# A change to a kernel

A Trainium2 kernel in Tile for eight cores. Each change is traced through the code before it is run; then its result is given, and at the end why.

## The inputs

From the reference program:

~~~python
kernel_name = 'mk_conv_attn_hybrid_d2_conv_nchw256_r2_97eb2b'
~~~

The reference program's inputs, by name, type and shape, before any split over the cores:

~~~text
x: bfloat16 [16, 128, 32, 32]
L0_conv_gamma: bfloat16 [128]
L0_conv_beta: bfloat16 [128]
L0_conv_run_mean: bfloat16 [128]
L0_conv_run_var: bfloat16 [128]
L0_conv_qkv_w: bfloat16 [384, 128]
L0_conv_qkv_b: bfloat16 [384]
L0_conv_out_w: bfloat16 [128, 128]
L0_conv_out_b: bfloat16 [128]
L1_attn_kln_weight: bfloat16 [8, 1, 16]
L1_attn_kln_bias: bfloat16 [8, 1, 16]
L1_attn_vln_weight: bfloat16 [8, 1, 16]
L1_attn_vln_bias: bfloat16 [8, 1, 16]
L1_ffn_gate_w: bfloat16 [128, 8]
L1_ffn_gate_b: bfloat16 [8]
L1_ffn_W1: bfloat16 [8, 128, 256]
L1_ffn_b1: bfloat16 [8, 256]
L1_ffn_W2: bfloat16 [8, 256, 128]
L1_ffn_b2: bfloat16 [8, 128]
~~~

## The kernel

This version passes the check below. Lines that stand in the diff are not repeated here, as marked.

~~~python
import concourse.tile as tile
from concourse import mybir, bass
from concourse.masks import make_identity
F32 = mybir.dt.float32
BF = mybir.dt.bfloat16
I32 = mybir.dt.int32
AF = mybir.ActivationFunctionType
# ... lines 8 to 13 stand in the diff
def kernel(tc, ins, outs):
    nc = tc.nc
    x = ins["x"]
    out = outs[0]
    from contextlib import ExitStack
    with ExitStack() as ctx:
# ... lines 20 to 82 stand in the diff
            a = wk.tile(shape, F32, name=nm + "a")
            nc.vector.tensor_scalar(out=sh[:], in0=v.bitcast(I32), scalar1=1, scalar2=None, op0=ALU.logical_shift_right)
            nc.vector.tensor_scalar(out=h[:], in0=v, scalar1=-0.5, scalar2=None, op0=ALU.mult)
            nc.vector.tensor_scalar(out=y.bitcast(I32), in0=sh[:], scalar1=-1.0, scalar2=1597463007.0, op0=ALU.mult, op1=ALU.add)
            for _ in range(2):
                nc.vector.tensor_tensor(out=a[:], in0=y, in1=y, op=ALU.mult)
# ... lines 89 to 146 stand in the diff
            nc.gpsimd.memset(bm[:], 1.0)
            nc.gpsimd.affine_select(out=bm[:], in_=bm[:], compare_op=ALU.is_ge, fill=0.0, base=0,
# ... lines 149 to 182 stand in the diff
            nc.vector.scalar_tensor_tensor(out=t2[:], in0=BVb[:], scalar=1.0 / 1024.0, in1=bmf, op0=ALU.mult, op1=ALU.mult)
            nc.vector.tensor_scalar(out=kWV[:], in0=t1[:], scalar1=kwc, scalar2=None, op0=ALU.mult)
# ... lines 185 to 203 stand in the diff
        C0 = cst.tile([128, 128], F32, name="C0")
        AV = {}
        def attn(b):
            steps = [(qh, kt, p) for qh in range(2) for kt in range(8) for p in range(2)]
            St = {}
            def smm(i):
                qh, kt, p = steps[i]
# ... lines 211 to 218 stand in the diff
            acc = None
            for i, (qh, kt, p) in enumerate(steps):
                if kt == 0 and p == 0:
                    acc = [pA.tile([128, 4, 2, 33], F32, name=f"acc{q}", tag=f"acc{q}") for q in range(2)]
                PT = ptp.tile([128, 2, 512], BF, name="PT")
                nc.scalar.activation(PT[:], St.pop(i)[:], AF.Exp, scale=SCALE)
                if i + 2 < len(steps):
                    smm(i + 2)
                for j in range(2):
                    for qt in range(4):
                        nc.tensor.matmul(acc[p][:, qt, j, :], PT[:, j, qt * 128:(qt + 1) * 128], VA[b][:, kt, 2 * p + j, :],
                                         start=(kt == 0 and j == 0 and qt == 0), stop=(kt == 7), skip_group_check=True)
                if kt == 7:
                    if p == 0:
                        av = wk.tile([128, 4, 4, 32], BF, name="av")
                        AV[b, qh] = av
                    rc = wk.tile([128, 4, 2, 1], F32, name="rc")
                    nc.vector.reciprocal(out=rc[:], in_=acc[p][:, :, :, 32:33])
# ... lines 237 to 286 stand in the diff
            nc.gpsimd.tensor_copy(out=RR[b][:, g * 4:(g + 1) * 4], in_=rs[:, 32:36])
            yield
            sd = wk.tile([128, 36], F32, name="sd")
            nc.vector.tensor_tensor(out=sd[:], in0=rs[:], in1=vv[:], op=ALU.mult)
            nc.vector.scalar_tensor_tensor(out=sd[:, 0:32].rearrange("p (k h) -> p k h", k=4),
                                           in0=sd[:, 32:36].unsqueeze(2).to_broadcast([128, 4, 8]), scalar=1e-5,
# ... lines 293 to 308 stand in the diff
            a2 = wk.tile([128, 128], F32, name="a2")
            a3 = wk.tile([128, 128], F32, name="a3")
            sdc = wk.tile([128, 1], F32, name="sdc")
            nc.vector.tensor_copy(out=sdc[:], in_=G[:, 128:129])
            nc.vector.tensor_tensor(out=a1[:], in0=G[:, 0:128], in1=kWV[:], op=ALU.mult)
            nc.vector.scalar_tensor_tensor(out=a2[:], in0=kBV[:], scalar=sdc[:, 0:1], in1=C0[:], op0=ALU.mult, op1=ALU.add)
            nc.vector.tensor_tensor(out=a3[:], in0=Sb[:], in1=bWV[:], op=ALU.mult)
            nc.vector.tensor_tensor(out=a1[:], in0=a1[:], in1=a2[:], op=ALU.add)
            Mb = wk.tile([128, 128], BF, name="Mb")
            nc.vector.tensor_tensor(out=Mb[:], in0=a1[:], in1=a3[:], op=ALU.add)
            yield
# ... lines 320 to 328 stand in the diff
            if g == 0:
                T2B[b] = big.tile([128, 8, 128], BF, name="T2B")
# ... lines 331 to 352 stand in the diff
                nc.vector.bn_aggr(out=mv[:, i, :], in_=st[:, i, :])
            nc.gpsimd.tensor_copy(out=T2B[b][:, g * 4:(g + 1) * 4, :], in_=t2[:])
            vv = wk.tile([128, 4], F32, name="vv2")
            nc.vector.tensor_scalar(out=vv[:], in0=mv[:, :, 1], scalar1=1e-5, scalar2=None, op0=ALU.add)
            r = wk.tile([128, 4], F32, name="r2")
            yield
            rsqrt(r[:], vv[:], [128, 4], "p2")
            u2 = wk.tile([128, 4, 128], BF, name="u2")
            for i in range(4):
                nc.vector.tensor_scalar(out=u2[:, i, :], in0=t2[:, i, :], scalar1=mv[:, i, 0:1], scalar2=r[:, i:i + 1], op0=ALU.subtract, op1=ALU.mult)
            yield
            up = mtile(BF, 512)
            for i in range(4):
                nc.tensor.transpose(up[:, i * 128:(i + 1) * 128], u2[:, i, :], idb[:])
            nc.vector.tensor_copy(out=U2T[b][:, g * 512:(g + 1) * 512], in_=up[:])
            yield
            lp = mtile(F32, 32)
# ... lines 370 to 405 stand in the diff
            nc.vector.reciprocal(out=ex[:], in_=ex[:])
            nc.vector.scalar_tensor_tensor(out=ex[:], in0=th[:], scalar=1.0, in1=ex[:], op0=ALU.add, op1=ALU.mult)
# ... lines 408 to 414 stand in the diff
            cp = mtile(BF, 512)
            for i in range(4):
                nc.tensor.transpose(cp[0:8, i * 128:(i + 1) * 128], cw[:, i, :], idb[:])
# ... lines 418 to 467 stand in the diff
        def drive(main, bg, per):
            n = 0.0
            for _ in main:
                n += per
                while n >= 1:
                    n -= 1
                    next(bg, None)
# ... lines 475 to 483 stand in the diff
        drain(bg)
        drive(a0, p1(0, 0), 0.5)
        a1 = attn(1)
        bg = chain(p1(0, 1), kv(0), p2(0, 0), p2(0, 1))
# ... lines 488 to 498 stand in the diff
~~~

## The check

Each version is built for the chip and then run in the instruction-level simulator with its race detector on. The run must end, and the outputs must be finite and agree with the reference within bounds. A version can fail by a data race, a semaphore race, a deadlock, NaN or inf, wrong values, a read of memory that it has not written, or a refusal by the build. The simulator fills memory that was never written with NaN and refuses most reads of bytes that still belong to an earlier tile. Tile gives a tile its slot at its first write; tiles of one tag take their slots in the order in which the code first writes them, while other ready work may be reordered; a deadlock over slots is found when the kernel is built.

## Change 1, to the kernel above

~~~diff
--- before.py
+++ after.py
@@ -8,6 +8,7 @@
 ALU = mybir.AluOpType
 AX = mybir.AxisListType
 NB = 2
+MANUAL = {mybir.EngineType.PE, mybir.EngineType.Activation, mybir.EngineType.DVE, mybir.EngineType.SP}
 SCALE = 1.0 / (128.0 ** 0.5)
 def input_shard_spec():
     return {"x": (("core_a", "core_b", "hbm"), None, None, None)}
@@ -20,63 +21,69 @@
         cst = ctx.enter_context(tc.tile_pool(name="cst", bufs=1))
         big = ctx.enter_context(tc.tile_pool(name="big", bufs=2))
         wk = ctx.enter_context(tc.tile_pool(name="wk", bufs=2))
-        ptp = ctx.enter_context(tc.tile_pool(name="ptp", bufs=8))
+        ptp = ctx.enter_context(tc.tile_pool(name="ptp", bufs=5))
         pS = ctx.enter_context(tc.tile_pool(name="pS", bufs=2, space=bass.MemoryType.PSUM))
         pA = ctx.enter_context(tc.tile_pool(name="pA", bufs=1, space=bass.MemoryType.PSUM))
+        snd = ctx.enter_context(tc.tile_pool(name="snd", bufs=1))
         dram = ctx.enter_context(tc.tile_pool(name="dram", bufs=2, space=bass.MemoryType.DRAM))
         pM = ctx.enter_context(tc.tile_pool(name="pM", bufs=2, space=bass.MemoryType.PSUM))
+        if MANUAL:
+            ctx.enter_context(tc.manual_schedule(engines=MANUAL))
         def mtile(dt, n):
             return pM.tile([128, n], dt, name="m", tag="m")
-        idf = cst.tile([128, 128], F32, name="idf")
-        make_identity(nc, idf[:])
-        idb = cst.tile([128, 128], BF, name="idb")
-        nc.vector.tensor_copy(out=idb[:], in_=idf[:])
-        ones = cst.tile([128, 128], BF, name="ones")
-        nc.vector.memset(ones[:], 1.0)
-        VR = cst.tile([32, 128], BF, name="VR")
-        nc.vector.memset(VR[:], 0.0)
-        epsc = cst.tile([128, 1], F32, name="epsc")
-        nc.vector.memset(epsc[:], 1e-5)
+        bnp = cst.tile([128, 2], BF, name="bnp")
         Wn = cst.tile([128, 3, 128], BF, name="Wn")
         X = cst.tile([128, NB, 1024], BF, name="X")
-        bnp = cst.tile([128, 4], BF, name="bnp")
+        V1 = cst.tile([5, 128], BF, name="V1")
+        V2 = cst.tile([19, 128], BF, name="V2")
         xv = x[:, :, :, :].rearrange("b c h w -> c b (h w)")
         def colap(name):
             return ins[name][:].rearrange("(c o) -> c o", o=1)
+        def row(tl, r, name):
+            nc.sync.dma_start(out=tl[r:r + 1, :], in_=ins[name][:].rearrange("(o c) -> o c", o=1))
         with nc.allow_non_contiguous_dma(reason="per-channel parameters"):
-            nc.sync.dma_start(out=bnp[:, 3:4], in_=colap("L0_conv_run_var"))
-            nc.scalar.dma_start(out=Wn[:], in_=ins["L0_conv_qkv_w"][:, :].rearrange("(j p) c -> p j c", p=128))
-            nc.sync.dma_start(out=bnp[:, 0:1], in_=colap("L0_conv_gamma"))
-            nc.scalar.dma_start(out=X[:, 0, 0:512], in_=xv[:, 0, 0:512])
-            nc.sync.dma_start(out=X[:, 0, 512:1024], in_=xv[:, 0, 512:1024])
-            nc.sync.dma_start(out=bnp[:, 1:2], in_=colap("L0_conv_beta"))
-            nc.scalar.dma_start(out=bnp[:, 2:3], in_=colap("L0_conv_run_mean"))
-        def row(name, r):
-            nc.sync.dma_start(out=VR[r:r + 1, :], in_=ins[name][:].rearrange("(o c) -> o c", o=1))
+            nc.sync.dma_start(out=bnp[:, 0:1], in_=colap("L0_conv_run_var"))
+            nc.scalar.dma_start(out=bnp[:, 1:2], in_=colap("L0_conv_gamma"))
+        nc.sync.dma_start(out=Wn[:], in_=ins["L0_conv_qkv_w"][:, :].rearrange("(j p) c -> p j c", p=128))
+        nc.scalar.dma_start(out=X[:, 0, 0:512], in_=xv[:, 0, 0:512])
+        row(V1, 0, "L0_conv_run_mean")
+        row(V1, 1, "L0_conv_beta")
         nc.sync.dma_start(
-            out=VR[9:12, :].rearrange("t (h d) -> t h d", h=4),
+            out=V1[2:5, :].rearrange("t (h d) -> t h d", h=4),
             in_=ins["L0_conv_qkv_b"][:].rearrange("(h t d) -> t h d", h=4, t=3))
-        row("L0_conv_out_b", 4)
-        for nm, r in (("L1_attn_kln_weight", 5), ("L1_attn_kln_bias", 6)):
-            nc.sync.dma_start(out=VR[r:r + 1, :], in_=ins[nm][:, :, :].rearrange("h o d -> o (h d)"))
-        nc.sync.dma_start(out=VR[12:28, :], in_=ins["L1_ffn_b1"][:, :].rearrange("e (c p) -> (e c) p", p=128))
+        nc.sync.dma_start(out=X[:, 0, 512:1024], in_=xv[:, 0, 512:1024])
+        idb = cst.tile([128, 128], BF, name="idb")
+        make_identity(nc, idb[:])
+        ones = cst.tile([128, 128], BF, name="ones")
+        epsc = cst.tile([128, 1], F32, name="epsc")
+        nc.vector.memset(epsc[:], 1e-5)
+        nc.vector.memset(ones[:], 1.0)
+        QZ = {}
+        for b in range(NB):
+            QZ[b] = big.tile([128, 4, 1024], BF, name="QZ")
+            nc.gpsimd.memset(QZ[b][:], 0.0)
+        row(V2, 0, "L0_conv_out_b")
+        for nm, r in (("L1_attn_kln_weight", 1), ("L1_attn_kln_bias", 2)):
+            nc.sync.dma_start(out=V2[r:r + 1, :], in_=ins[nm][:, :, :].rearrange("h o d -> o (h d)"))
+        nc.sync.dma_start(out=V2[3:19, :], in_=ins["L1_ffn_b1"][:, :].rearrange("e (c p) -> (e c) p", p=128))
         nc.sync.dma_start(out=X[:, 1, :], in_=xv[:, 1, :])
         OWn = cst.tile([128, 128], BF, name="OWn")
-        nc.sync.dma_start(out=OWn[:], in_=ins["L0_conv_out_w"][:, :])
         WVb = cst.tile([128, 128], BF, name="WVb")
-        nc.sync.dma_start(out=WVb[:], in_=ins["L1_attn_vln_weight"][:, :, :].rearrange("h o d -> o (h d)").to_broadcast([128, 128]))
         BVb = cst.tile([128, 128], BF, name="BVb")
-        nc.sync.dma_start(out=BVb[:], in_=ins["L1_attn_vln_bias"][:, :, :].rearrange("h o d -> o (h d)").to_broadcast([128, 128]))
         GW = cst.tile([128, 8], BF, name="GW")
-        nc.sync.dma_start(out=GW[:], in_=ins["L1_ffn_gate_w"][:, :])
         GBb = cst.tile([128, 8], BF, name="GBb")
-        nc.sync.dma_start(out=GBb[:], in_=ins["L1_ffn_gate_b"][:].rearrange("(o c) -> o c", o=1).to_broadcast([128, 8]))
         B2 = cst.tile([8, 128], BF, name="B2")
-        nc.sync.dma_start(out=B2[:], in_=ins["L1_ffn_b2"][:, :])
         W1 = cst.tile([128, 8, 256], BF, name="W1")
-        nc.sync.dma_start(out=W1[:], in_=ins["L1_ffn_W1"][:, :, :].rearrange("e d h -> d e h"))
         W2 = cst.tile([128, 8, 2, 128], BF, name="W2")
-        nc.sync.dma_start(out=W2[:], in_=ins["L1_ffn_W2"][:, :, :].rearrange("e (c p) d -> p e c d", p=128))
+        def late_loads():
+            nc.sync.dma_start(out=OWn[:], in_=ins["L0_conv_out_w"][:, :])
+            nc.sync.dma_start(out=WVb[:], in_=ins["L1_attn_vln_weight"][:, :, :].rearrange("h o d -> o (h d)").to_broadcast([128, 128]))
+            nc.sync.dma_start(out=BVb[:], in_=ins["L1_attn_vln_bias"][:, :, :].rearrange("h o d -> o (h d)").to_broadcast([128, 128]))
+            nc.sync.dma_start(out=GW[:], in_=ins["L1_ffn_gate_w"][:, :])
+            nc.sync.dma_start(out=GBb[:], in_=ins["L1_ffn_gate_b"][:].rearrange("(o c) -> o c", o=1).to_broadcast([128, 8]))
+            nc.sync.dma_start(out=B2[:], in_=ins["L1_ffn_b2"][:, :])
+            nc.sync.dma_start(out=W1[:], in_=ins["L1_ffn_W1"][:, :, :].rearrange("e d h -> d e h"))
+            nc.sync.dma_start(out=W2[:], in_=ins["L1_ffn_W2"][:, :, :].rearrange("e (c p) d -> p e c d", p=128))
         def rsqrt(y, v, shape, nm):
             sh = wk.tile(shape, I32, name=nm + "s")
             h = wk.tile(shape, F32, name=nm + "h")
@@ -89,58 +96,99 @@
                 nc.vector.tensor_tensor(out=a[:], in0=a[:], in1=h[:], op=ALU.mult)
                 nc.vector.scalar_tensor_tensor(out=y, in0=a[:], scalar=1.5, in1=y, op0=ALU.add, op1=ALU.mult)
         sdv = cst.tile([128, 1], F32, name="sdv")
-        nc.scalar.activation(sdv[:], bnp[:, 3:4], AF.Sqrt, bias=epsc[:, 0:1])
+        warm = cst.tile([128, 1], F32, name="warm")
+        nc.scalar.activation(warm[:], epsc[:], AF.Sqrt)
+        nc.scalar.activation(sdv[:], bnp[:, 0:1], AF.Sqrt, bias=epsc[:, 0:1])
+        nc.scalar.activation(warm[:], epsc[:], AF.Exp)
         nc.vector.reciprocal(out=sdv[:], in_=sdv[:])
         sg = cst.tile([128, 1], F32, name="sg")
-        nc.vector.tensor_tensor(out=sg[:], in0=sdv[:], in1=bnp[:, 0:1], op=ALU.mult)
-        tb0 = cst.tile([128, 1], F32, name="tb0")
-        nc.vector.tensor_tensor(out=tb0[:], in0=sg[:], in1=bnp[:, 2:3], op=ALU.mult)
-        tb = cst.tile([128, 1], BF, name="tb")
-        nc.vector.tensor_tensor(out=tb[:], in0=bnp[:, 1:2], in1=tb0[:], op=ALU.subtract)
+        nc.vector.tensor_tensor(out=sg[:], in0=sdv[:], in1=bnp[:, 1:2], op=ALU.mult)
         wps = mtile(BF, 384)
         for j in range(3):
             nc.tensor.transpose(wps[:, j * 128:(j + 1) * 128], Wn[:, j, :], idb[:])
         wview = wps[:].rearrange("c (h t d) -> c t h d", h=4, t=3)
         WTs = cst.tile([128, 3, 128], BF, name="WTs")
         WTu = cst.tile([128, 3, 128], BF, name="WTu")
-        for t in (0, 2):
-            nc.vector.tensor_copy(out=WTu[:, t, :].rearrange("c (h d) -> c h d", h=4), in_=wview[:, t])
-        for t in (1, 0, 2):
+        for t in (1, 0):
             nc.vector.tensor_scalar(out=WTs[:, t, :].rearrange("c (h d) -> c h d", h=4), in0=wview[:, t], scalar1=sg[:, 0:1], scalar2=None, op0=ALU.mult)
-        vps = mtile(BF, 32)
-        nc.tensor.transpose(vps[:], VR[:], idb[0:32, 0:32])
-        cols = cst.tile([128, 32], F32, name="cols")
-        nc.vector.tensor_copy(out=cols[:], in_=vps[:])
-        bps = mtile(F32, 4)
-        for t in (0, 2):
-            nc.tensor.matmul(bps[:, t:t + 1], WTu[:, t, :], tb[:], start=True, stop=True)
+        nc.vector.tensor_copy(out=WTu[:, 0, :].rearrange("c (h d) -> c h d", h=4), in_=wview[:, 0])
         bq = cst.tile([128, 3], F32, name="bq")
-        for t in (0, 2):
-            nc.vector.tensor_tensor(out=bq[:, t:t + 1], in0=bps[:, t:t + 1], in1=cols[:, 9 + t:10 + t], op=ALU.add)
+        cols = cst.tile([128, 5], F32, name="cols")
+        cols2 = cst.tile([128, 19], F32, name="cols2")
         QT, KT, VA = {}, {}, {}
-        def qkv(b):
+        def kmm(b, ck):
+            p = mtile(F32, 512)
+            nc.tensor.matmul(p[:], WTs[:, 1, :], X[:, b, ck * 512:(ck + 1) * 512], start=True, stop=True)
+            return p
+        def qkv_tiles(b):
             QT[b] = big.tile([128, 1024], BF, name="QT")
             KT[b] = big.tile([128, 1024], BF, name="KT")
             VA[b] = big.tile([128, 8, 4, 33], BF, name="VA")
             nc.gpsimd.memset(VA[b][:, :, :, 32:33], 1.0)
-            def kq(t, ck):
-                p = mtile(F32, 512)
-                nc.tensor.matmul(p[:], WTs[:, t, :], X[:, b, ck * 512:(ck + 1) * 512], start=True, stop=True)
-                if t == 1:
-                    nc.vector.tensor_copy(out=KT[b][:, ck * 512:(ck + 1) * 512], in_=p[:])
-                elif b == 0:
-                    nc.scalar.activation(QT[b][:, ck * 512:(ck + 1) * 512], p[:], AF.Identity, bias=bq[:, 0:1])
-                else:
-                    nc.vector.tensor_scalar(out=QT[b][:, ck * 512:(ck + 1) * 512], in0=p[:], scalar1=bq[:, 0:1], scalar2=None, op0=ALU.add)
-            def vv(g):
-                p = mtile(F32, 512)
-                for i in range(4):
-                    kt = g * 4 + i
-                    nc.tensor.matmul(p[:, i * 128:(i + 1) * 128], X[:, b, kt * 128:(kt + 1) * 128], WTs[:, 2, :], start=True, stop=True)
-                nc.vector.tensor_copy(out=VA[b][:, g * 4:(g + 1) * 4, :, 0:32],
-                                      in_=p[:].rearrange("p (k h d) -> p k h d", k=4, h=4))
-            for f, a in ((kq, (1, 0)), (kq, (0, 0)), (vv, (0,)), (kq, (1, 1)), (vv, (1,)), (kq, (0, 1))):
-                f(*a)
+        def kev(b, ck, p):
+            nc.vector.tensor_copy(out=KT[b][:, ck * 512:(ck + 1) * 512], in_=p[:])
+        def qmm(b, ck):
+            p = mtile(F32, 512)
+            nc.tensor.matmul(p[:], WTs[:, 0, :], X[:, b, ck * 512:(ck + 1) * 512], start=True, stop=True)
+            return p
+        def qev(b, ck, p, act):
+            c = slice(ck * 512, (ck + 1) * 512)
+            if act:
+                nc.scalar.activation(QT[b][:, c], p[:], AF.Identity, bias=bq[:, 0:1])
+            else:
+                nc.vector.tensor_scalar(out=QT[b][:, c], in0=p[:], scalar1=bq[:, 0:1], scalar2=None, op0=ALU.add)
+            for h in range(4):
+                nc.sync.dma_start(out=QZ[b][32 * h:32 * h + 32, h, c], in_=QT[b][32 * h:32 * h + 32, c])
+        def vv_(b, g):
+            p = mtile(F32, 512)
+            for i in range(4):
+                kt = g * 4 + i
+                nc.tensor.matmul(p[:, i * 128:(i + 1) * 128], X[:, b, kt * 128:(kt + 1) * 128], WTs[:, 2, :], start=True, stop=True)
+            nc.vector.tensor_copy(out=VA[b][:, g * 4:(g + 1) * 4, :, 0:32],
+                                  in_=p[:].rearrange("p (k h d) -> p k h d", k=4, h=4))
+        qkv_tiles(0)
+        kp = kmm(0, 0)
+        nc.scalar.activation(KT[0][:, 0:128], kp[:, 0:128], AF.Identity)
+        vps = pA.tile([128, 8], BF, name="vps", tag="acc0")
+        nc.tensor.transpose(vps[:, 0:5], V1[:], idb[0:5, 0:5])
+        nc.vector.tensor_copy(out=cols[:], in_=vps[:, 0:5])
+        tb0 = cst.tile([128, 1], F32, name="tb0")
+        nc.vector.tensor_tensor(out=tb0[:], in0=sg[:], in1=cols[:, 0:1], op=ALU.mult)
+        tb = cst.tile([128, 1], BF, name="tb")
+        nc.vector.tensor_tensor(out=tb[:], in0=cols[:, 1:2], in1=tb0[:], op=ALU.subtract)
+        bps = pA.tile([128, 4], F32, name="bps", tag="acc1")
+        nc.tensor.matmul(bps[:, 0:1], WTu[:, 0, :], tb[:], start=True, stop=True)
+        nc.vector.tensor_tensor(out=bq[:, 0:1], in0=bps[:, 0:1], in1=cols[:, 2:3], op=ALU.add)
+        nc.scalar.activation(KT[0][:, 128:512], kp[:, 128:512], AF.Identity)
+        for t, dst in ((2, WTs), (2, WTu)):
+            if dst is WTs:
+                nc.vector.tensor_scalar(out=dst[:, t, :].rearrange("c (h d) -> c h d", h=4), in0=wview[:, t], scalar1=sg[:, 0:1], scalar2=None, op0=ALU.mult)
+            else:
+                nc.vector.tensor_copy(out=dst[:, t, :].rearrange("c (h d) -> c h d", h=4), in_=wview[:, t])
+        qp = qmm(0, 0)
+        qev(0, 0, qp, True)
+        late_loads()
+        def qkv_rest0():
+            vv_(0, 0)
+            yield
+            kp = kmm(0, 1)
+            kev(0, 1, kp)
+            yield
+            vv_(0, 1)
+            yield
+            qp = qmm(0, 1)
+            qev(0, 1, qp, False)
+            yield
+        def qkv1():
+            qkv_tiles(1)
+            for ck in range(2):
+                kp = kmm(1, ck)
+                yield
+                kev(1, ck, kp)
+                qp = qmm(1, ck)
+                yield
+                qev(1, ck, qp, False)
+                vv_(1, ck)
                 yield
         K = {}
         def consts():
@@ -149,34 +197,32 @@
                                     pattern=[[-16, 8], [0, 16]], channel_multiplier=1)
             nc.gpsimd.affine_select(out=bm[:], in_=bm[:], compare_op=ALU.is_ge, fill=0.0, base=15,
                                     pattern=[[16, 8], [0, 16]], channel_multiplier=-1)
-            nc.gpsimd.iota(rev[:], pattern=[[-1, 8]], base=8, channel_multiplier=0, allow_small_or_imprecise_dtypes=True)
-            nc.gpsimd.memset(zero[:], 0.0)
-            nc.vector.tensor_scalar(out=Cm[:], in0=idf[:], scalar1=-1.0 / 128.0, scalar2=None, op0=ALU.add)
-            nc.vector.scalar_tensor_tensor(out=Cg[:], in0=bmf, scalar=-1.0 / 16.0, in1=idf[:], op0=ALU.mult, op1=ALU.add)
-            nc.vector.tensor_copy(out=RX[:, 0:128], in_=idf[:])
-            nc.vector.tensor_copy(out=RX[:, 128:256], in_=Cg[:])
-            yield
-            p = mtile(BF, 128)
-            nc.tensor.transpose(p[:], OWn[:], idb[:])
-            nc.vector.tensor_copy(out=RW[:, 0:128], in_=p[:])
-            p = mtile(F32, 256)
-            nc.tensor.matmul(p[:, 0:128], OWn[:], Cg[:], start=True, stop=True)
-            nc.tensor.matmul(p[:, 128:256], Cm[:], OWn[:], start=True, stop=True)
-            nc.vector.tensor_copy(out=RW[:, 128:256], in_=p[:, 0:128])
-            nc.vector.tensor_copy(out=COW[:], in_=p[:, 128:256])
-            yield
+            yield
+            nc.vector.tensor_scalar(out=Cm[:], in0=idb[:], scalar1=-1.0 / 128.0, scalar2=None, op0=ALU.add)
+            nc.vector.scalar_tensor_tensor(out=RXd[:, 0:128], in0=bmf, scalar=-1.0 / 16.0, in1=idb[:], op0=ALU.mult, op1=ALU.add)
+            nc.vector.tensor_scalar(out=RXd[:, 128:136], in0=bm[:, :, 0], scalar1=0.25, scalar2=-1.0 / 32.0, op0=ALU.mult, op1=ALU.add)
+            p = mtile(BF, 256)
+            nc.tensor.transpose(p[:, 0:128], OWn[:], idb[:])
+            nc.tensor.transpose(p[:, 128:147], V2[:], idb[0:19, 0:19])
+            nc.vector.tensor_copy(out=RWt[:], in_=p[:, 0:128])
+            nc.vector.tensor_copy(out=cols2[:], in_=p[:, 128:147])
+            yield
+            p = mtile(F32, 272)
+            nc.tensor.matmul(p[:, 0:136], OWn[:], RXd[:], start=True, stop=True)
+            nc.tensor.matmul(p[:, 136:264], Cm[:], OWn[:], start=True, stop=True)
+            nc.tensor.matmul(p[:, 264:265], WTu[:, 2, :], tb[:], start=True, stop=True)
+            nc.vector.tensor_copy(out=RWd[:], in_=p[:, 0:136])
+            nc.vector.tensor_copy(out=COW[:], in_=p[:, 136:264])
             bvc = cst.tile([128, 1], BF, name="bvc")
-            nc.vector.tensor_copy(out=bvc[:], in_=bq[:, 2:3])
+            nc.vector.tensor_tensor(out=bvc[:], in0=p[:, 264:265], in1=cols[:, 4:5], op=ALU.add)
+            yield
             p = mtile(F32, 4)
-            nc.tensor.matmul(p[:, 0:1], RW[:, 0:128], bvc[:], start=True, stop=True)
+            nc.tensor.matmul(p[:, 0:1], RWt[:], bvc[:], start=True, stop=True)
             obc = cst.tile([128, 1], F32, name="obc")
-            nc.vector.tensor_tensor(out=obc[:], in0=p[:, 0:1], in1=cols[:, 4:5], op=ALU.add)
+            nc.vector.tensor_tensor(out=obc[:], in0=p[:, 0:1], in1=cols2[:, 0:1], op=ALU.add)
             nc.vector.tensor_scalar(out=OBC[:], in0=ones[:], scalar1=obc[:, 0:1], scalar2=None, op0=ALU.mult)
-            p = mtile(F32, 256)
-            nc.tensor.matmul(p[:], OBC[:], RX[:], start=True, stop=True)
-            nc.vector.tensor_copy(out=OB[:], in_=p[:])
-            yield
-            kwc, kbc = cols[:, 5:6], cols[:, 6:7]
+            yield
+            kwc, kbc = cols2[:, 1:2], cols2[:, 2:3]
             t1 = cst.tile([128, 128], F32, name="cst1")
             t2 = cst.tile([128, 128], F32, name="cst2")
             nc.vector.scalar_tensor_tensor(out=t1[:], in0=WVb[:], scalar=1.0 / 1024.0, in1=bmf, op0=ALU.mult, op1=ALU.mult)
@@ -185,19 +231,16 @@
             nc.vector.tensor_scalar(out=bWV[:], in0=t1[:], scalar1=kbc, scalar2=None, op0=ALU.mult)
             nc.vector.tensor_scalar(out=kBV[:], in0=t2[:], scalar1=kwc, scalar2=None, op0=ALU.mult)
             nc.vector.tensor_scalar(out=t2[:], in0=t2[:], scalar1=kbc, scalar2=1024.0, op0=ALU.mult, op1=ALU.mult)
-            nc.vector.tensor_tensor(out=C0[:], in0=t2[:], in1=idf[:], op=ALU.add)
+            nc.vector.tensor_tensor(out=C0[:], in0=t2[:], in1=idb[:], op=ALU.add)
             yield
         bm = cst.tile([128, 8, 16], F32, name="bm")
         bmf = bm[:].rearrange("p h d -> p (h d)")
-        rev = cst.tile([128, 8], F32, name="rev")
-        zero = cst.tile([128, 8], F32, name="zero")
         Cm = cst.tile([128, 128], BF, name="Cm")
-        Cg = cst.tile([128, 128], BF, name="Cg")
-        RX = cst.tile([128, 256], BF, name="RX")
-        RW = cst.tile([128, 256], BF, name="RW")
+        RXd = cst.tile([128, 136], BF, name="RXd")
+        RWd = cst.tile([128, 136], BF, name="RWd")
+        RWt = cst.tile([128, 128], BF, name="RWt")
         COW = cst.tile([128, 128], BF, name="COW")
         OBC = cst.tile([128, 128], BF, name="OBC")
-        OB = cst.tile([128, 256], F32, name="OB")
         kWV = cst.tile([128, 128], F32, name="kWV")
         bWV = cst.tile([128, 128], F32, name="bWV")
         kBV = cst.tile([128, 128], F32, name="kBV")
@@ -211,8 +254,12 @@
                 S = pS.tile([128, 2, 512], F32, name="S", tag="S")
                 for j in range(2):
                     h = 2 * p + j
-                    nc.tensor.matmul(S[:, j, :], KT[b][32 * h:32 * h + 32, kt * 128:(kt + 1) * 128],
-                                     QT[b][32 * h:32 * h + 32, qh * 512:(qh + 1) * 512], start=True, stop=True)
+                    if b == 0 and i < 8:
+                        nc.tensor.matmul(S[:, j, :], KT[b][32 * h:32 * h + 32, kt * 128:(kt + 1) * 128],
+                                         QT[b][32 * h:32 * h + 32, qh * 512:(qh + 1) * 512], start=True, stop=True)
+                    else:
+                        nc.tensor.matmul(S[:, j, :], KT[b][:, kt * 128:(kt + 1) * 128],
+                                         QZ[b][:, h, qh * 512:(qh + 1) * 512], start=True, stop=True)
                 St[i] = S
             smm(0)
             smm(1)
@@ -237,50 +284,49 @@
                     nc.vector.tensor_tensor(out=av[:, :, 2 * p:2 * p + 2, :], in0=acc[p][:, :, :, 0:32],
                                             in1=rc[:].to_broadcast([128, 4, 2, 32]), op=ALU.mult)
                 yield
-        AVT, TF, NN, RR = {}, {}, {}, {}
+        AVT, NN, RR, XT, AT = {}, {}, {}, {}, {}
         T2B, U2T, CWT, CWB = {}, {}, {}, {}
         def p1(b, g):
             if g == 0:
                 AVT[b] = big.tile([128, 1024], BF, name="AVT")
-                TF[b] = big.tile([128, 8, 128], F32, name="TF")
                 NN[b] = big.tile([128, 8, 132], BF, name="NN")
                 RR[b] = big.tile([128, 8], F32, name="RR")
+                XT[b] = big.tile([128, 256], BF, name="XT")
+                AT[b] = big.tile([128, 256], BF, name="AT")
                 nc.gpsimd.memset(NN[b][:, :, 128:129], 1.0)
+                nc.gpsimd.tensor_copy(out=XT[b][:, 0:128], in_=idb[:])
+                nc.gpsimd.tensor_copy(out=AT[b][:, 0:128], in_=RWt[:])
             av = AV[b, g]
-            t = TF[b]
             tp = mtile(BF, 512)
             for qt in range(4):
                 nc.tensor.transpose(tp[:, qt * 128:(qt + 1) * 128], av[:, qt].rearrange("p h d -> p (h d)"), idb[:])
             nc.vector.tensor_copy(out=AVT[b][:, g * 512:(g + 1) * 512], in_=tp[:])
             yield
-            d = wk.tile([128, 4, 128], BF, name="d")
-            st = wk.tile([128, 4, 6], F32, name="st")
-            mv = wk.tile([128, 4, 2], F32, name="mv")
+            d = wk.tile([128, 4, 136], BF, name="d")
             for i2 in range(2):
-                p = mtile(F32, 512)
+                p = mtile(F32, 272)
                 for i in range(2):
                     tt = g * 4 + i2 * 2 + i
-                    o = p[:, i * 256:(i + 1) * 256]
-                    nc.tensor.matmul(o, AVT[b][:, tt * 128:(tt + 1) * 128], RW[:], start=True, stop=False)
-                    nc.tensor.matmul(o, X[:, b, tt * 128:(tt + 1) * 128], RX[:], start=False, stop=True)
-                pv = p[:].rearrange("p (k s c) -> p k s c", k=2, s=2)
-                nc.vector.tensor_tensor(out=d[:, i2 * 2:i2 * 2 + 2, :], in0=pv[:, :, 1, :],
-                                        in1=OB[:, 128:256].unsqueeze(1).to_broadcast([128, 2, 128]), op=ALU.add)
-                nc.vector.tensor_tensor(out=t[:, g * 4 + i2 * 2:g * 4 + i2 * 2 + 2, :], in0=pv[:, :, 0, :],
-                                        in1=OB[:, 0:128].unsqueeze(1).to_broadcast([128, 2, 128]), op=ALU.add)
-            yield
-            sq = wk.tile([128, 4, 128], BF, name="sq")
+                    o = p[:, i * 136:(i + 1) * 136]
+                    nc.tensor.matmul(o, X[:, b, tt * 128:(tt + 1) * 128], RXd[:], start=True, stop=False)
+                    nc.tensor.matmul(o, OBC[:], RXd[:], start=False, stop=False)
+                    nc.tensor.matmul(o, AVT[b][:, tt * 128:(tt + 1) * 128], RWd[:], start=False, stop=True)
+                nc.vector.tensor_copy(out=d[:, i2 * 2:i2 * 2 + 2, :].rearrange("p k c -> p (k c)"), in_=p[:])
+                yield
+            sq = wk.tile([128, 4, 136], BF, name="sq")
             nc.vector.tensor_tensor(out=sq[:], in0=d[:], in1=d[:], op=ALU.mult)
             vv = wk.tile([128, 36], F32, name="vv")
-            ss = wk.tile([128, 32], F32, name="ss")
-            nc.vector.tensor_reduce(out=ss[:], in_=sq[:].rearrange("p k (h d) -> p (k h) d", d=16), axis=AX.X, op=ALU.add)
-            yield
-            for i in range(4):
-                nc.vector.bn_stats(out=st[:, i, :], in_=t[:, g * 4 + i, :])
-            nc.vector.tensor_scalar(out=vv[:, 0:32], in0=ss[:], scalar1=1.0 / 15.0, scalar2=None, op0=ALU.mult)
-            for i in range(4):
-                nc.vector.bn_aggr(out=mv[:, i, :], in_=st[:, i, :])
-            nc.vector.tensor_scalar(out=vv[:, 32:36], in0=mv[:, :, 1], scalar1=1e-5, scalar2=None, op0=ALU.add)
+            ss = wk.tile([128, 4, 8], F32, name="ss")
+            s9 = wk.tile([128, 4], F32, name="s9")
+            s1 = wk.tile([128, 4], F32, name="s1")
+            nc.vector.tensor_reduce(out=s9[:], in_=sq[:, :, 128:136], axis=AX.X, op=ALU.add)
+            for k in range(2):
+                nc.vector.tensor_reduce(out=ss[:, 2 * k:2 * k + 2, :], in_=sq[:, 2 * k:2 * k + 2, 0:128].rearrange("p k (h d) -> p k h d", d=16), axis=AX.X, op=ALU.add)
+            yield
+            nc.vector.tensor_reduce(out=s1[:], in_=ss[:], axis=AX.X, op=ALU.add)
+            nc.vector.tensor_scalar(out=vv[:, 0:32], in0=ss[:].rearrange("p k h -> p (k h)"), scalar1=1.0 / 15.0, scalar2=None, op0=ALU.mult)
+            nc.vector.tensor_tensor(out=s1[:], in0=s1[:], in1=s9[:], op=ALU.add)
+            nc.vector.tensor_scalar(out=vv[:, 32:36], in0=s1[:], scalar1=1.0 / 128.0, scalar2=1e-5, op0=ALU.mult, op1=ALU.add)
             yield
             rs = wk.tile([128, 36], F32, name="rs")
             rsqrt(rs[:], vv[:], [128, 36], "p1")
@@ -293,16 +339,17 @@
                                            in1=sd[:, 0:32].rearrange("p (k h) -> p k h", k=4), op0=ALU.mult, op1=ALU.add)
             nc.vector.reciprocal(out=sd[:, 0:32], in_=sd[:, 0:32])
             nc.vector.tensor_tensor(out=NN[b][:, g * 4:(g + 1) * 4, 0:128].rearrange("p k (h d) -> p k h d", d=16),
-                                    in0=d[:].rearrange("p k (h d) -> p k h d", d=16),
+                                    in0=d[:, :, 0:128].rearrange("p k (h d) -> p k h d", d=16),
                                     in1=sd[:, 0:32].rearrange("p (k h) -> p k h", k=4).unsqueeze(3).to_broadcast([128, 4, 8, 16]), op=ALU.mult)
             yield
-        MM = {}
         def kv(b):
             n = NN[b]
             G = mtile(F32, 132)
             Sb = mtile(F32, 128)
             for tt in range(8):
                 nc.tensor.matmul(G[:, 0:129], n[:, tt, 0:128], n[:, tt, 0:129], start=(tt == 0), stop=(tt == 7))
+                if tt == 3:
+                    yield
             for tt in range(8):
                 nc.tensor.matmul(Sb[:], ones[:], n[:, tt, 0:128], start=(tt == 0), stop=(tt == 7))
             a1 = wk.tile([128, 128], F32, name="a1")
@@ -320,9 +367,8 @@
             mp = mtile(F32, 256)
             nc.tensor.matmul(mp[:, 0:128], Cm[:], Mb[:], start=True, stop=True)
             nc.tensor.matmul(mp[:, 128:256], COW[:], Mb[:], start=True, stop=True)
-            Mc = wk.tile([128, 256], BF, name="Mc")
-            nc.vector.tensor_copy(out=Mc[:], in_=mp[:])
-            MM[b] = Mc
+            nc.vector.tensor_copy(out=XT[b][:, 128:256], in_=mp[:, 0:128])
+            nc.vector.tensor_copy(out=AT[b][:, 128:256], in_=mp[:, 128:256])
             yield
         bc = [128, 4, 8]
         def p2(b, g):
@@ -331,22 +377,24 @@
                 U2T[b] = big.tile([128, 1024], BF, name="U2T")
                 CWT[b] = big.tile([8, 1024], BF, name="CWT")
                 CWB[b] = big.tile([128, 8, 1024], BF, name="CWB")
-            t = TF[b]
-            Mc = MM[b]
-            p = mtile(F32, 512)
-            for i in range(4):
-                tt = g * 4 + i
-                o = p[:, i * 128:(i + 1) * 128]
-                nc.tensor.matmul(o, X[:, b, tt * 128:(tt + 1) * 128], Mc[:, 0:128], start=True, stop=False)
-                nc.tensor.matmul(o, OBC[:], Mc[:, 0:128], start=False, stop=False)
-                nc.tensor.matmul(o, AVT[b][:, tt * 128:(tt + 1) * 128], Mc[:, 128:256], start=False, stop=True)
             t2 = wk.tile([128, 4, 128], F32, name="t2")
             st = wk.tile([128, 4, 6], F32, name="st2")
             mv = wk.tile([128, 4, 2], F32, name="mv2")
-            for i in range(4):
-                tt = g * 4 + i
-                nc.vector.scalar_tensor_tensor(out=t2[:, i, :], in0=p[:, i * 128:(i + 1) * 128], scalar=RR[b][:, tt:tt + 1], in1=t[:, tt, :], op0=ALU.mult, op1=ALU.add)
-            yield
+            for i2 in range(2):
+                p = mtile(F32, 512)
+                for i in range(2):
+                    tt = g * 4 + i2 * 2 + i
+                    o = p[:, i * 256:(i + 1) * 256]
+                    nc.tensor.matmul(o, X[:, b, tt * 128:(tt + 1) * 128], XT[b][:], start=True, stop=False)
+                    nc.tensor.matmul(o, OBC[:], XT[b][:], start=False, stop=False)
+                    nc.tensor.matmul(o, AVT[b][:, tt * 128:(tt + 1) * 128], AT[b][:], start=False, stop=True)
+                for i in range(2):
+                    tt = g * 4 + i2 * 2 + i
+                    k = i2 * 2 + i
+                    nc.vector.tensor_copy(out=t2[:, k, :], in_=p[:, i * 256:i * 256 + 128])
+                    nc.vector.scalar_tensor_tensor(out=t2[:, k, :], in0=p[:, i * 256 + 128:i * 256 + 256], scalar=RR[b][:, tt:tt + 1],
+                                                   in1=t2[:, k, :], op0=ALU.mult, op1=ALU.add)
+                yield
             for i in range(4):
                 nc.vector.bn_stats(out=st[:, i, :], in_=t2[:, i, :])
             for i in range(4):
@@ -370,36 +418,25 @@
             for i in range(4):
                 tt = g * 4 + i
                 nc.tensor.matmul(lp[:, i * 8:(i + 1) * 8], U2T[b][:, tt * 128:(tt + 1) * 128], GW[:], start=True, stop=True)
-            lg = wk.tile(bc, F32, name="lg")
-            nc.vector.tensor_tensor(out=lg[:], in0=lp[:].rearrange("p (k e) -> p k e", e=8), in1=GBb[:].unsqueeze(1).to_broadcast(bc), op=ALU.add)
             def T(nm, sh=bc):
                 return wk.tile(sh, F32, name=nm)
-            def rmax(src, nm):
-                m = T(nm, [128, 4])
-                nc.vector.tensor_reduce(out=m[:], in_=src, axis=AX.X, op=ALU.max)
-                return m[:].unsqueeze(2).to_broadcast(bc)
             def TT(o, a, b_, op):
                 nc.vector.tensor_tensor(out=o, in0=a, in1=b_, op=op)
-            revb = rev[:].unsqueeze(1).to_broadcast(bc)
-            m1 = rmax(lg[:], "m1")
+            lg = T("lg")
+            TT(lg[:], lp[:].rearrange("p (k e) -> p k e", e=8), GBb[:].unsqueeze(1).to_broadcast(bc), ALU.add)
+            v8 = T("v8")
+            for i in range(4):
+                nc.vector.max(out=v8[:, i, :], in_=lg[:, i, :])
             z = T("z")
-            TT(z[:], lg[:], m1, ALU.subtract)
+            TT(z[:], lg[:], v8[:, :, 0:1].to_broadcast(bc), ALU.subtract)
             th = T("th")
             nc.scalar.activation(th[:], z[:], AF.Tanh, scale=0.5)
-            yield
-            def onehot(src, mx, nm):
-                k = T(nm)
-                TT(k[:], src, mx, ALU.is_equal)
-                TT(k[:], k[:], revb, ALU.mult)
-                mm = rmax(k[:], nm + "m")
-                TT(k[:], k[:], mm, ALU.is_equal)
-                return k
-            o1 = onehot(z[:], zero[:, 0:4].unsqueeze(2).to_broadcast(bc), "o1")
-            z2 = T("z2")
-            nc.vector.scalar_tensor_tensor(out=z2[:], in0=o1[:], scalar=-1e30, in1=z[:], op0=ALU.mult, op1=ALU.add)
-            m2 = rmax(z2[:], "m2")
-            o2 = onehot(z2[:], m2, "o2")
-            TT(o1[:], o1[:], o2[:], ALU.add)
+            nc.vector.memset(v8[:, :, 2:8], 3e38)
+            yield
+            lr = T("lr")
+            for i in range(4):
+                nc.vector.match_replace(out=lr[:, i, :], in_to_replace=v8[:, i, :], in_values=lg[:, i, :], imm_value=3e38)
+            TT(lr[:], lr[:], lg[:], ALU.not_equal)
             yield
             ex = T("ex")
             nc.vector.tensor_scalar(out=ex[:], in0=th[:], scalar1=-1.0, scalar2=1.0, op0=ALU.mult, op1=ALU.add)
@@ -408,7 +445,7 @@
             sm = T("smx", [128, 4])
             nc.vector.tensor_reduce(out=sm[:], in_=ex[:], axis=AX.X, op=ALU.add)
             nc.vector.reciprocal(out=sm[:], in_=sm[:])
-            TT(ex[:], ex[:], o1[:], ALU.mult)
+            TT(ex[:], ex[:], lr[:], ALU.mult)
             cw = wk.tile(bc, BF, name="cw")
             TT(cw[:], ex[:], sm[:].unsqueeze(2).to_broadcast(bc), ALU.mult)
             yield
@@ -418,50 +455,86 @@
             nc.vector.tensor_copy(out=CWT[b][:, g * 512:(g + 1) * 512], in_=cp[0:8, :])
             cd = dram.tile([8, 512], BF, name="cd")
             nc.sync.dma_start(out=cd[:], in_=CWT[b][:, g * 512:(g + 1) * 512])
-            for h in range(2):
-                nc.sync.dma_start(out=CWB[b][:, 4 * h:4 * h + 4, g * 512:(g + 1) * 512],
-                                  in_=cd[4 * h:4 * h + 4, :].unsqueeze(0).to_broadcast([128, 4, 512]))
-            yield
-        MINE = {}
-        EVERY = {}
-        def ffn(b):
-            MINE[b] = big.tile([128, 1024], BF, name="MINE")
-            y = [pA.tile([128, 512], F32, name=f"y{ck}", tag=f"acc{ck}") for ck in range(2)]
-            for ck in range(2):
-                nc.tensor.matmul(y[ck][:], B2[:], CWT[b][:, ck * 512:(ck + 1) * 512], start=True, stop=False, skip_group_check=True)
+            for h in range(4):
+                nc.sync.dma_start(out=CWB[b][:, 2 * h:2 * h + 2, g * 512:(g + 1) * 512],
+                                  in_=cd[2 * h:2 * h + 2, :].unsqueeze(0).to_broadcast([128, 2, 512]))
+            yield
+        UNITS = [(0, (0, 1)), (1, (0,)), (1, (1,))]
+        ov = out[:, :, :, :].rearrange("(r b) c h w -> b c r (h w)", b=2)
+        steps = [(u, k) for u in range(3) for k in range(16 if u == 0 else 8)]
+        ZT, HM, Y = {}, {}, {}
+        LAG = 2
+        def w1(i):
+            u, k = steps[i]
+            b, gs = UNITS[u]
+            zt = pS.tile([128, 2, 512], F32, name="zt", tag="S")
+            for j in range(2):
+                e, hc, g = (k // 2, k % 2, gs[j]) if len(gs) == 2 else (k, j, gs[0])
+                nc.tensor.matmul(zt[:, j, :], W1[:, e, hc * 128:(hc + 1) * 128], U2T[b][:, g * 512:(g + 1) * 512], start=True, stop=True)
+            ZT[i] = zt
+        def yinit(u):
+            b, gs = UNITS[u]
+            Y[u] = {}
+            for g in gs:
+                y = pA.tile([128, 512], F32, name=f"y{g}", tag=f"acc{g}")
+                nc.tensor.matmul(y[:], B2[:], CWT[b][:, g * 512:(g + 1) * 512], start=True, stop=False, skip_group_check=True)
                 for i in range(4):
-                    nc.tensor.matmul(y[ck][:, i * 128:(i + 1) * 128], T2B[b][:, ck * 4 + i, :], idb[:], start=False, stop=False, skip_group_check=True)
-            ZT = {}
-            def w1(k):
-                e, hc = k // 2, k % 2
-                zt = pS.tile([128, 1024], F32, name="zt", tag="S")
-                for ck in range(2):
-                    nc.tensor.matmul(zt[:, ck * 512:(ck + 1) * 512], W1[:, e, hc * 128:(hc + 1) * 128], U2T[b][:, ck * 512:(ck + 1) * 512], start=True, stop=True)
-                ZT[k] = zt
+                    nc.tensor.matmul(y[:, i * 128:(i + 1) * 128], T2B[b][:, g * 4 + i, :], idb[:], start=False, stop=False, skip_group_check=True)
+                Y[u][g] = y
+        def gelu(i):
+            u, k = steps[i]
+            b, gs = UNITS[u]
+            zt = ZT.pop(i)
+            ht = ptp.tile([128, 2, 512], BF, name="ht")
+            hm = ptp.tile([128, 2, 512], BF, name="hm")
+            if len(gs) == 2:
+                nc.scalar.activation(ht[:], zt[:], AF.Gelu, bias=cols2[:, 3 + k:4 + k])
+                cwb = CWB[b][:, k // 2, :].rearrange("p (j t) -> p j t", j=2)
+            else:
+                for j in range(2):
+                    nc.scalar.activation(ht[:, j, :], zt[:, j, :], AF.Gelu, bias=cols2[:, 3 + 2 * k + j:4 + 2 * k + j])
+                cwb = CWB[b][:, k, gs[0] * 512:(gs[0] + 1) * 512].unsqueeze(1).to_broadcast([128, 2, 512])
+            HM[i] = hm
+            eng = nc.gpsimd if (u == 0 and k % 3 == 1) else nc.vector
+            eng.tensor_tensor(out=hm[:], in0=ht[:], in1=cwb, op=ALU.mult)
+        def w2(i):
+            u, k = steps[i]
+            b, gs = UNITS[u]
+            if k == 0:
+                yinit(u)
+            hm = HM.pop(i)
+            n = 16 if u == 0 else 8
+            for j in range(2):
+                e, hc, g = (k // 2, k % 2, gs[j]) if len(gs) == 2 else (k, j, gs[0])
+                last = k == n - 1 and (len(gs) == 2 or j == 1)
+                nc.tensor.matmul(Y[u][g][:], W2[:, e, hc, :], hm[:, j, :], start=False, stop=last, skip_group_check=True)
+            if k == n - 1:
+                finish(u)
+        def finish(u):
+            b, gs = UNITS[u]
+            T = 512 * len(gs)
+            mine = snd.tile([128, T], BF, name=f"mine{u}")
+            every = snd.tile([128, 8, T], BF, name=f"every{u}")
+            for n, g in enumerate(gs):
+                nc.vector.tensor_copy(out=mine[:, n * 512:(n + 1) * 512], in_=Y[u][g][:])
+            with tc.collective(replica_groups=[list(range(8))], shared_outs=[every[:]], sems=1) as cc:
+                (recv,) = cc.sems
+                cc.remote_dma_broadcast_einops(every[:], mine[:], remote_sem=recv, repeat="R p f -> S p R f")
+                cc.wait_inc(recv, 16, acquire=[every[:]])
+            for r in range(8):
+                nc.sync.dma_start(out=ov[b][:, r, gs[0] * 512:gs[0] * 512 + T], in_=every[:, r, :])
+        def ffn():
             w1(0)
             w1(1)
-            for k in range(16):
-                e, hc = k // 2, k % 2
-                ht = ptp.tile([128, 1024], BF, name="ht")
-                nc.scalar.activation(ht[:], ZT.pop(k)[:], AF.Gelu, bias=cols[:, 12 + k:13 + k])
-                if k + 2 < 16:
-                    w1(k + 2)
-                hm = ptp.tile([128, 1024], BF, name="hm")
-                nc.vector.tensor_tensor(out=hm[:], in0=ht[:], in1=CWB[b][:, e, :], op=ALU.mult)
-                for ck in range(2):
-                    nc.tensor.matmul(y[ck][:], W2[:, e, hc, :], hm[:, ck * 512:(ck + 1) * 512], start=False, stop=(k == 15), skip_group_check=True)
-                yield
-            for ck in range(2):
-                nc.vector.tensor_copy(out=MINE[b][:, ck * 512:(ck + 1) * 512], in_=y[ck][:])
-            EVERY[b] = big.tile([128, 8, 1024], BF, name="EVERY")
-            with tc.collective(replica_groups=[list(range(8))], shared_outs=[EVERY[b][:]], sems=1) as cc:
-                (recv,) = cc.sems
-                cc.remote_dma_broadcast_einops(EVERY[b][:], MINE[b][:], remote_sem=recv, repeat="R p f -> S p R f")
-                cc.wait_inc(recv, 16, acquire=[EVERY[b][:]])
-            ov = out[:, :, :, :].rearrange("(r b) c h w -> b c r (h w)", b=2)
-            for r in range(8):
-                nc.sync.dma_start(out=ov[b][:, r, :], in_=EVERY[b][:, r, :])
-            yield
+            for i in range(len(steps)):
+                yield
+                gelu(i)
+                if i + 2 < len(steps):
+                    w1(i + 2)
+                if i >= LAG:
+                    w2(i - LAG)
+            for i in range(len(steps) - LAG, len(steps)):
+                w2(i)
         def chain(*gens):
             for g in gens:
                 yield from g
@@ -475,9 +548,8 @@
         def drain(bg):
             for _ in bg:
                 pass
-        drain(qkv(0))
         a0 = attn(0)
-        bg = chain(consts(), qkv(1))
+        bg = chain(qkv_rest0(), consts(), qkv1())
         for i in range(16):
             next(a0)
             next(bg, None)
@@ -488,11 +560,9 @@
         for i in range(16):
             next(a1)
             next(bg, None)
-            next(bg, None)
         bg = chain(bg, p1(1, 0))
-        drive(a1, bg, 1.0)
+        drive(a1, bg, 1.2)
         drain(bg)
         bg = chain(p1(1, 1), kv(1), p2(1, 0), p2(1, 1))
-        drive(ffn(0), bg, 2.0)
+        drive(ffn(), bg, 1.3)
         drain(bg)
-        drain(ffn(1))
~~~

### Trace

1. Hunks in the diff's order.
 - Head: `MANUAL` names four engines.
 - Pools and loads: `ptp` goes from 8 to 5 bufs, `snd` is new, `tc.manual_schedule` is entered; `VR` is split into `V1[5,128]` and `V2[19,128]`; `QZ` is memset on gpsimd; `late_loads` holds the weight loads.
 - Projections: `qkv` becomes `kmm/kev/qmm/qev/vv_`, with `vps` and `bps` in tags acc0 and acc1; `qkv_rest0` and `qkv1` are generators.
 - `consts`: `RXd`, `RWd`, `RWt`, `cols2` replace `RX`, `RW`, `OB`.
 - `smm`: two operand forms.
 - `p1`, `kv`, `p2`: `XT`, `AT`, width 136, `max` and `match_replace`.
 - `ffn`: one generator over three units, three collectives.
 - Drivers: `drain(qkv(0))` is removed, and `bg = chain(qkv_rest0(), consts(), qkv1())`.

2. Space. `big` per copy: QZ 8192, QT and KT 4096, VA 2112, AVT 2048, NN 2112, RR 32, XT and AT 1024, T2B, U2T and CWT 6144, CWB 16384; that is 42144, twice 84288. `snd`: 2048 + 16384 + 2 × (1024 + 8192) = 36864. `ptp`: 3 tags × 5 × 2048 = 30720. These total 151872, leaving about 61000 of the roughly 208 KiB that the Trainium skill's SBUF page calls usable. `cst` (X, W1 and W2 at 4096 each, plus small tiles) and `wk` come to roughly 40000. The margin exceeds 5 KiB. PSUM: S takes two banks × 2, acc0 and acc1 one each, m two: eight.

3. Startup slots of tag "m". `wps` is the first tile, `kp` the second. `qp = qmm(0, 0)` is the third and needs the slot of `wps` or of `kp`. The last readers of `wps` are the `(2, WTs)` and `(2, WTu)` copies, written just before `qmm`, so program order on DVE lets them finish first. `vps` and `bps` sit in acc0 and acc1 and are read before the first `acc` tile. No cycle forms here.

4. Small parameters. `row(V1, 0, mean)`, `row(V1, 1, beta)`, and `V1[2:5]` carry q, k and v biases, so `cols[:, 2:3]` is the q bias and `cols[:, 4:5]` the v bias, as used. `V2` rows 0, 1, 2, 3:19 match `cols2[:, 0:1]`, `1:2`, `2:3` and `3 + k`. The transposes have odd widths 5 and 19; the Trainium skill's PSUM page says an odd count zeroes the half-word after the last element, which is column 5 of `vps` and column 147 of `p`, neither read.

5. `smm` for b = 0. For i < 8, kt is 0 to 3 and qh is 0, so it reads KT columns 0:512 and QT columns 0:512, written by the two `KT[0]` activations and `qev(0, 0, qp, True)` before `a0` starts. `smm(8)` is called in step i = 6, after six bg trips; `kev(0, 1, kp)` is in trip 2. `smm(16)` is called in step 14; `qev(0, 1, ...)` is in trip 4. Both K and Q are ready in the traced order. The zero rows of QZ come from the gpsimd memset.

6. Is V ready too? The removed `drain(qkv(0))` ran `vv(0)` and `vv(1)` before attention. Now `vv_(0, 0)` exists only inside `qkv_rest0`, the first part of `bg`. Before the driver, `qkv_tiles(0)` writes only `VA[b][:, :, :, 32:33]` by memset. The driver is:
 `for i in range(16): next(a0); next(bg, None)`.
 The first `next(a0)` runs `smm(0)`, `smm(1)`, then loop step i = 0 up to its `yield`. That step, in lines the diff leaves alone, issues the exp, `smm(2)`, and eight matmuls with `VA[b][:, kt, 2 * p + j, :]`, here `VA[0][:, 0, 0, :]` and `VA[0][:, 0, 1, :]`, all 33 columns. No yield stands between `smm(1)` and these matmuls, and no lag separates exp from the V product. Columns 0:32 have no earlier writer.

7. Could dependency tracking repair it? The read is written first and the V copy second, so the tracked relation is write-after-read: `vv_(0, 0)`'s copy into `VA[0][:, 0:4, :, 0:32]` is held until those matmuls have read. With PE in `MANUAL`, the matmuls of step 0 also precede those of `vv_(0, 0)` on the same queue. So on every schedule the first PV matmuls consume never-written bytes. VA[0] is the first tile of its tag, so no older tile's contents stand there; the fill is NaN.

8. Extent. Step 1 (kt = 0, p = 1) follows the first bg trip, so its V is present, and step 8 (kt = 4) follows `vv_(0, 1)` in trip 3. Only heads 0 and 1 at kt = 0 and qh = 0 are hit, but acc[0] for qh = 0 accumulates over kt, so the bad values would persist through `av` into the output.

9. Remaining places. `w1(16)` runs in step 14 of `ffn`, after 15 yields at 1.3, so 19 bg trips. `p1(1, 1)` yields seven times, `kv(1)` three, and `p2(1, 0)` writes U2T by its fifth, about 15: ready. `w1(24)` in step 22 has 29 trips against about 24. `gelu(16)` has 22 trips against 19 for the CWB load. `yinit(1)` takes acc0 after `finish(0)` copied it out. `kv` with its extra yield holds both "m" slots, but the attention main loop takes none. `drive(a0, p1(0, 0), 0.5)` gives eight trips against seven. Nothing in these precedes step 6's fault.

10. Weighing. The build shows no certain refusal or slot cycle in the printed lines. The first fault met is the read of `VA[0][:, 0, 0:2, 0:32]` ahead of its only writer, certain on every schedule and very early in the run. It should be reported as a read of unwritten memory; the alternative is the same fault seen as NaN. The forecast is failure by an unwritten read.

Verdict before the run: it reads memory that it has not written, or goes out of bounds (chance of passing: 4 in 100).

### Result

The version read memory that it had not written, or went out of bounds.

~~~text
concourse.bass_interp.WorkerFailure: Worker process crashed during simulation: 1 (exit code 1), 2 (exit code 1), 3 (exit code 1), 4 (exit code 1), 5 (exit code 1), 6 (exit code 1), 7 (exit code 1), 8 (exit code 1)
Worker 1 raised RuntimeError: Attempt to read data for sbuf tensor VA_183 (id: 34) accessed memory that's partially uninitialized
(The other workers' errors are in this exception's `raised`, and on stderr.)
~~~

## Trying a fix

Step 6 of the trace found this fault: the message's `VA_183` is `VA[0]`, whose columns 0:32 the first PV matmuls read before `vv_(0, 0)` runs. A repair must issue that call before the first PV matmuls; the later `vv_(0, 1)` already precedes step i = 8.

~~~diff
--- before.py
+++ after.py
@@ -168,8 +168,7 @@
         qp = qmm(0, 0)
         qev(0, 0, qp, True)
+        vv_(0, 0)
         late_loads()
         def qkv_rest0():
-            vv_(0, 0)
-            yield
             kp = kmm(0, 1)
             kev(0, 1, kp)
~~~

All heads of `VA[0]` for kt 0 to 3 are now written before attention starts, from `WTs[:, 2]` and `X[:, 0, 0:512]`, both written earlier. The fourth "m" tile takes the slot of an earlier one, and the readers of `wps`, `kp` and `qp` all stand before it, so no slot cycle forms. The remaining background parts move one trip earlier, which only helps their readers. A fault in the reworked `p2` or in the three collectives could still have been hidden, but none shows in the printed lines. Chance of passing: 84 in 100.

The patched version passed the check.

The pass confirms that `vv_(0, 0)` ahead of attention cures the fault; the patched version was not run on a chip. It gives up one piece of background overlap, since V for kt 0 to 3 is now issued before `smm(0)`. Putting `next(bg, None)` before `next(a0)` would, by the same program order, also write V before its first read (not run). "The remaining background parts move one trip earlier" holds only for the first chain, as `drain(bg)` ends it before `p1(0, 0)` starts.

## Why change 1 failed

The deciding rule comes from the check: a version can fail by a read of memory that it has not written. Program order must therefore put the writer of V before its first reader. In the first kernel `drain(qkv(0))` did so for both halves of V, and the change removed it.

A chip would be harmed (not run): no write of V precedes the read in the code, so leftover SBUF bytes would enter `acc` and the output.

The trace in hindsight. Step 6 decided it and holds.

Step 9 has one false statement: "`kv` with its extra yield holds both "m" slots". At the yield under `if tt == 3:` only G has been written; Sb is first written after it, so one slot is held there.

Step 7's use of `MANUAL` for the queue order rests on a guess, as the code of `manual_schedule` is not printed; the write-after-read relation suffices without it. The result settles step 10's doubt: the read itself was refused, ahead of any NaN report. The pass of the patched version bears out that the remaining places in step 9 held no second fault that the check can find.

To carry over. When a producer that was drained before a loop becomes a background generator, run the first trip by hand: see which generator is advanced first, and whether a yield separates the consumer's first read from its start. Then count the trips for every later part in the same way: each part's writer must be issued before that part's first reader.
